# A change to a kernel

A Trainium2 kernel in raw Bass. Each change is traced through the code before it is run; then its result is given, and at the end why.

## The inputs

The reference program's inputs, by name, type and shape:

~~~text
x: float32 [4, 2048, 512]
ctx_1024: float32 [4, 77, 512]
mask_1x1xSxS2_bk0: bool [1, 1, 2048, 77]
L0_xattn_Wq: float32 [512, 512]
L0_xattn_bq: float32 [512]
L0_xattn_Wk: float32 [512, 512]
L0_xattn_bk: float32 [512]
L0_xattn_Wv: float32 [512, 512]
L0_xattn_bv: float32 [512]
L0_xattn_Wo: float32 [512, 512]
L0_xattn_bo: float32 [512]
L0_ffn_w_gate: float32 [1408, 512]
L0_ffn_w_up: float32 [1408, 512]
L0_ffn_w_down: float32 [512, 1408]
~~~

## The kernel

This version passes the check below. Parts that the changes do not touch are left out, as marked.

~~~python
from collections import namedtuple
from contextlib import ExitStack
import concourse.bass as bass
from concourse import mybir
ALU = mybir.AluOpType
ACT = mybir.ActivationFunctionType
AX_X = mybir.AxisListType.X
F32 = mybir.dt.float32
BF16 = mybir.dt.bfloat16
U32 = mybir.dt.uint32
P = 128
BANK = 512
QUAD = 32
FP4_BLOCK = 16
# ... lines 15 to 20 left out
def at_least(eng, sem, value):
    if not isinstance(value, int) or value > 0:
        eng.wait_ge(sem, value)
Job = namedtuple("Job", "name src val sq mag tot res sc nb divided squared done")
class Steps:
    def __init__(self, eng, sem):
        self.eng, self.sem, self.count, self.last = eng, sem, 0, None
    def did(self, instruction, signal=None, value=None):
        if signal is None:
            self.count += 1
            signal, value = self.sem, self.count
# ... lines 32 to 34 left out
    def after(self, step=None):
        signal, value = step or self.last
        self.eng.wait_ge(signal, value)
    def restart(self):
        if self.count:
            self.eng.wait_ge(self.sem, self.count)
            self.eng.sem_clear(self.sem)
        self.count, self.last = 0, None
def xattn_fp4_ffn_kernel(nc, x, ctx, mask, wq, bq, wk, bk, wv, bv, wo, bo, w_gate, w_up, w_down, out):
    BATCH, SEQ, D = x.shape
    KEYS = ctx.shape[1]
    INNER = w_gate.shape[0]
# ... lines 47 to 49 left out
    IC = INNER // P
# ... lines 51 to 55 left out
    VW = DK + 1
    V_LOADS = 16 * KJ * GH
    TILES = BATCH * SEQ // P
    TPB = SEQ // P
    CHUNKS = 4
    CW = INNER // CHUNKS
    HALF = INNER // 2
    SM_SCALE = float(DK) ** -0.5
# ... lines 64 to 71 stand in the diff
    k_scratch = nc.dram_tensor("k_scratch", [BATCH, P, 2 * GROUPS * KEYS], BF16, kind="Internal").ap()
    v_scratch = nc.dram_tensor("v_scratch", [BATCH, KEYS, 2 * D], BF16, kind="Internal").ap()
    x1_scratch = nc.dram_tensor("x1_scratch", [TILES, P, D], F32, kind="Internal").ap()
    with ExitStack() as es:
        def sb(name, shape, dt=F32):
            return es.enter_context(nc.sbuf_tensor(name, shape, dt))
        def sem(name):
            return es.enter_context(nc.semaphore(name))
# ... lines 80 to 87 left out
        down_ps = bank[6]
        q_bank = o_bank = bank[7]
        quarter = [slice(r * DK, (r + 1) * DK) for r in range(GH)]
        wqT = sb("wqT", [P, 2, KC, D], BF16)
        woT = sb("woT", [P, 2, KC, D], BF16)
        wguT = sb("wguT", [P, 2, 2, KC, INNER], BF16)
        wdT = sb("wdT", [P, 2, IC, D], BF16)
        k_cur = sb("k_cur", [P, 2, GROUPS, KEYS], BF16)
        v_cur = sb("v_cur", [P, 2, GROUPS, KJ, VW + 1], BF16)
        ident = sb("ident", [P, P])
        ident_b = sb("ident_b", [P, P], BF16)
        ones_b = sb("ones_b", [3 * QUAD, P], BF16)
        bq_col = sb("bq_col", [P, GROUPS])
        bk_col = sb("bk_col", [P, GROUPS])
        bv_col = sb("bv_col", [P, KC])
        bv_rep = sb("bv_rep", [P, 2, KC, P], BF16)
        bo_all = sb("bo_all", [P, D])
        io_room = sb("io_room", [P, 4, D])
        x_in, xb, xn, out_sb = (io_room[:, n, :] for n in range(4))
        t_room = sb("t_room", [P, 4, 2, KC, P], BF16)
        xnT, qT, oT, xqT = (t_room[:, n] for n in range(4))
        halves = sb("halves", [P, 3, 2, D], BF16)
        xn_h, o_h, xq_h = (halves[:, n] for n in range(3))
        mask_raw = sb("mask_raw", [P, KEYS], mask.dtype)
        mask_b = sb("mask_b", [P, KEYS], BF16)
        neg_max = sb("neg_max", [P, HEADS])
        inv_sum = sb("inv_sum", [P, HEADS])
        probs = sb("probs", [P, HEADS, KW])
        p_h = sb("p_h", [P, 2, 2, KJ, GROUPS // 2 * P], BF16)
# ... lines 117 to 123 stand in the diff
               (("stats", 6), ("mean_var", 2), ("var_eps", 1), ("rstd", 1), ("shift", 1))] for n in range(2)]
        (ln1_stats_sb, ln1_mean_var, ln1_var_eps, ln1_rstd_sb, ln1_shift), \
            (ln2_stats_sb, ln2_mean_var, ln2_var_eps, ln2_rstd_sb, ln2_shift) = ([t[:] for t in tensors] for tensors in ln)
        minus_half = sb("minus_half", [P, 1])
        eps = sb("eps", [P, 1])
        q_room = sb("q_room", [P, 5, D])
        xn2, xv, o_sb, xs, xq = (q_room[:, n, :] for n in range(5))
        x_sc = sb("x_sc", [P, 4, D // FP4_BLOCK])
# ... lines 132 to 141 stand in the diff
        ends = [0]
        for size in (w_size, w_size, c_size, k_size, v_size, w_size):
            ends.append(ends[-1] + size)
# ... lines 145 to 152 left out
            wq_room.bitcast(F32), ph_room[:, 0:w_size].bitcast(F32))]
        wo_bv = q_room[:, 4, :]
        ctx_raw = io_room[0:KEYS, :, :]
# ... lines 156 to 166 stand in the diff
             "bk_ready w_val w_square w_grid w_sum w_sub w_quant w_ps w_hi w_lo").split())
        (mask_ready, xb_ready, ln1_stats, ln1_rstd, xn_ready, xn_hi, xn_lo, q_ps, qT_hi, qT_lo,
         s_ps, s_max, exp_done, p0_hi, p1_hi, p0_lo, p1_lo, pv_done, o_ready, o_hi, o_lo, o_ps, x1_done,
         ln2_stats, ln2_rstd, xn2_ready, xq_val, xq_square, xq_ready, xq_hi, xq_lo) = (
             sem(n) for n in (
# ... lines 172 to 181 stand in the diff
        attention_fills = [weight_fills(0, wkT), [("ctx", kc) for kc in range(KC)], weight_fills(1, wvT),
                           [("keys", g) for g in range(GROUPS)], weight_fills(2, wqT),
                           [("values", b) for b in range(BATCH)], weight_fills(3, woT), []]
# ... lines 185 to 202 left out
        def blocks(t):
            return t.rearrange("p (b k) -> p b k", k=FP4_BLOCK)
        def spread(sc, row, nb):
            return sc[:, row, 0:nb].unsqueeze(2).to_broadcast([P, nb, FP4_BLOCK])
# ... lines 207 to 210 left out
        def tiles(eng, step, gate_up, weights_end):
# ... lines 212 to 214 left out
            with eng.Fori(WOVEN + 1, IC) as i:
# ... lines 216 to 225 left out
        def _(sp):
            def down_rows(i):
                at_least(sp, w_val, 2 * i)
                sp.dma_start(raw[:], w_down[i * P:(i + 1) * P, :]).then_inc(w_loaded, 16)
            def load_keys(b):
                sp.dma_start(k_cur[:].rearrange("p s g k -> p (s g k)"),
                             k_scratch[bass.ds(b, 1)].rearrange("a p w -> (a p) w")).then_inc(k_loaded, 16)
            def load_values(b):
                for j in range(KJ):
                    keys = slice(j * DK, min((j + 1) * DK, KEYS))
                    for r in range(GH):
                        row = r * DK
                        sp.dma_start(v_cur[row:row + keys.stop - keys.start, :, :, j, 0:DK].rearrange("p s g d -> p (s g) d"),
# ... lines 239 to 241 left out
            sp.dma_start(attn_raw[0], wk.rearrange("(n p) k -> p n k", p=P)).then_inc(wk_loaded, 16)
            sp.dma_start(ctx_raw, ctx.rearrange("b k d -> k b d")).then_inc(ctx_loaded, 16)
            sp.dma_start(attn_raw[1], wv.rearrange("(n p) k -> p n k", p=P)).then_inc(wv_loaded, 16)
            down_rows(1)
            sp.dma_start(attn_raw[2], wq.rearrange("(n p) k -> p n k", p=P)).then_inc(wq_loaded, 16)
            sp.dma_start(attn_raw[3], wo.rearrange("(n p) k -> p n k", p=P)).then_inc(wo_loaded, 16)
            sp.dma_start(bo_all[:], bo.rearrange("(a d) -> a d", a=1).to_broadcast([P, D])).then_inc(bo_loaded, 16)
            down_rows(2)
            sp.wait_ge(prep_lo, KEYS_DONE)
            sp.dma_start(k_scratch.rearrange("b p w -> p b w"), k_all.rearrange("p b s g k -> p b (s g k)")).then_inc(kv_stored, 16)
            down_rows(3)
            sp.wait_ge(prep_lo, VALUES_DONE)
            sp.dma_start(v_scratch.rearrange("b p w -> p b w"), v_all.rearrange("p b s d -> p b (s d)")).then_inc(kv_stored, 16)
            def gate_up_rows(i):
                sp.wait_ge(w_val, 2 * i + 2 * KC)
                sp.dma_start(raw[:, 0:D], w_gate[bass.ds(i * P, P), :]).then_inc(w_loaded, 16)
                sp.dma_start(raw[:, D:2 * D], w_up[bass.ds(i * P, P), :]).then_inc(w_loaded, 16)
            gate_up_rows(0)
            sp.dma_start(x_in, x_t[0]).then_inc(x_loaded, 16)
            sp.dma_start(xb, x_t[0]).then_inc(xr_loaded, 16)
            sp.wait_ge(consts_done, 1)
            sp.wait_ge(kv_stored, 32)
            load_keys(0)
            load_values(0)
            sp.wait_ge(k_loaded, 16)
            sp.wait_ge(v_loaded, V_LOADS)
            sp.dma_start(mask_raw[:], mask_t[0]).then_inc(mask_loaded, 16)
            def after(semaphore, value):
                if not isinstance(value, int) or value > 0:
                    sp.wait_ge(semaphore, value)
                    sp.sem_inc(waits_passed, 1)
            def one(dram, t):
                return dram[bass.ds(t, 1)].rearrange("a p d -> (a p) d")
            def transposed(dst, halves, loaded):
                sp.dma_start_transpose(dst, halves).then_inc(loaded, 16)
            def step(n, j, weave=lambda point: None, values=None, keys=None):
# ... lines 278 to 280 left out
                if a is not None:
                    after(o_lo, a + 1)
                    after(o_ps, a)
                    transposed(oT.rearrange("p s k t -> p (s k) t"), o_h.rearrange("p s d -> p (s d)"), oT_loaded)
                if values is not None:
                    after(pv_done, GH * n)
                    load_values(values)
                if m is not None and existing(m + 1) is not None:
                    after(xn_ready, m + 1)
# ... lines 290 to 301 stand in the diff
                    if existing(a + 1) is not None:
                        sp.dma_start(xb, one(x_t, a + 1)).then_inc(xr_loaded, 16)
                if m is not None:
                    after(xn_lo, m + 1)
                    after(q_ps, m)
                    transposed(xnT.rearrange("p s k t -> p (s k) t"), xn_h.rearrange("p s d -> p (s d)"), xnT_loaded)
                def probabilities(pair):
                    after(p_lo[pair], n + 1)
                    after(pv_done, GH * n)
# ... lines 311 to 315 left out
                if keys is not None:
                    after(s_ps, GH * n + GH)
                    load_keys(keys)
                if n is not None:
                    if values is not None:
# ... lines 321 to 329 stand in the diff
                        after(k_loaded, 16 * (keys + 1))
                    sp.dma_start(mask_raw[:], one(mask_t, j + 1 if keys is None else 0)).then_inc(mask_loaded, 16)
                weave("end")
                if a is not None:
# ... lines 334 to 343 stand in the diff
                step(n, n, lambda point: gate_up_rows(next(rows)) if point in points else None)
            for i in range(WOVEN + 2, IC):
                gate_up_rows(i)
# ... lines 347 to 350 left out
            with sp.Fori(5, TPB - 1) as j:
                step(j, j)
            last_of_batch(0)
            with sp.Fori(1, BATCH - 1) as b:
                step(b * TPB, 0, values=b)
                with sp.Fori(1, TPB - 1) as j:
# ... lines 357 to 360 left out
            with sp.Fori(1, TPB - 2) as j:
# ... lines 362 to 364 left out
            sp.wait_ge(out_stored, 16 * TILES)
        @block.gpsimd
        def _(pool):
            own = Steps(pool, pool_step)
# ... lines 369 to 371 left out
            own.after()
            own.did(pool.memset(v_cur[:, HI, :, :, DK], 1.0))
# ... lines 374 to 376 left out
            own.after()
            own.did(pool.affine_select(out=ident[:], in_=ident[:], compare_op=ALU.not_equal, fill=1.0, base=0,
                                       pattern=[[-1, P]], channel_multiplier=1))
            own.after()
            own.did(pool.tensor_copy(ident_b[:], ident[:]), consts_done, 1)
            own.restart()
            def split_bv():
                own.did(pool.tensor_copy(bv_rep[:, HI], bv_col[:].unsqueeze(2).to_broadcast([P, KC, P])))
                own.after()
                own.did(pool.tensor_tensor(bv_rep[:, LO], bv_col[:].unsqueeze(2).to_broadcast([P, KC, P]),
                                           bv_rep[:, HI], ALU.subtract), biases_done, 1)
            def weight_end(half, width, at, *hq_free):
                cols = slice(half * width, (half + 1) * width)
                pool.wait_ge(w_sum, at)
                own.did(pool.tensor_tensor(hs[:, cols], hm[:, cols], hs[:, cols], ALU.subtract), w_sub, at)
                own.after()
# ... lines 393 to 399 stand in the diff
                               *((prep_ps, fills.index(("down", (i - 1, half + 1))) + 1) if i else ()))
                if i == 0:
                    pool.wait_ge(bias_loaded, 16 * 3)
                    split_bv()
            own.restart()
            for half in range(2):
                weight_end(half, D, 2 * KC + half + 1)
            def gate_up(i):
                for half in range(2):
                    weight_end(half, D, 2 * i + 2 * KC + half + 1, w_ps, 2 * i - 1 + half)
            def rsqrt(mean_var, var_eps, rstd, shift, done, value):
                own.did(pool.tensor_tensor(var_eps, mean_var[:, 1:2], eps[:], ALU.add))
                own.after()
                own.did(pool.tensor_tensor(rstd, var_eps, minus_half[:], ALU.pow))
                own.after()
                own.did(pool.tensor_scalar(shift, mean_var[:, 0:1], rstd, -1.0, ALU.mult, ALU.mult), done, value)
# ... lines 416 to 434 left out
        def _(pe):
            pe.wait_ge(consts_done, 1)
            waited = set()
            def split_product(dst, left, right, first=True, last=True):
                for n, (i, j) in enumerate(PRODUCTS):
                    ins = pe.matmul(dst, left(i), right(j), start=first and n == 0,
                                    stop=last and n == len(PRODUCTS) - 1)
                return ins
            for n, (kind, what) in enumerate(fills):
                ps = bank[n % 8]
                at_least(pe, prep_lo, n - 7)
                if kind == "weight":
# ... lines 447 to 450 left out
                    for r in range(KC):
                        ins = pe.transpose(ps[:, r * P:(r + 1) * P],
                                           attn_raw[which][:, r, kc * P:(kc + 1) * P], ident[:])
                elif kind == "ctx":
                    if what == 0:
                        pe.wait_ge(ctx_loaded, 16)
                    for b in range(BATCH):
                        ins = pe.transpose(ps[:, b * KEYS:(b + 1) * KEYS],
                                           ctx_raw[:, b, what * P:(what + 1) * P], ident[0:KEYS, 0:KEYS])
                elif kind == "keys":
                    if what == 0:
                        pe.wait_ge(prep_lo, CTX)
                    for kc in range(KC):
                        ins = split_product(ps[:, 0:BATCH * KEYS],
                                            lambda s: wkT[:, s, kc, what * P:(what + 1) * P],
                                            lambda s: ctxT[:, s, kc, :], kc == 0, kc == KC - 1)
                elif kind == "values":
                    if what == 0:
                        pe.wait_ge(prep_lo, WV)
                    for kc in range(KC):
                        ins = split_product(ps[0:KEYS, :],
                                            lambda s: ctxT[:, s, kc, what * KEYS:(what + 1) * KEYS],
                                            lambda s: wvT[:, s, kc, :], kc == 0, kc == KC - 1)
                elif kind == "down":
                    i, m = what
                    pe.wait_ge(w_quant, 2 * i + (1 if m == 0 else 2))
                    for c, k in enumerate(h_fills[m]):
                        ins = pe.transpose(ps[:, c * P:(c + 1) * P], hq[:, k * P:(k + 1) * P], ident[:])
                else:
                    pe.wait_ge(prep_lo, WO)
                    pe.wait_ge(biases_done, 1)
                    for kc in range(KC):
                        ins = split_product(ps[:], lambda s: bv_rep[:, s, kc, :], lambda s: woT[:, s, kc, :],
                                            kc == 0, kc == KC - 1)
                ins.then_inc(prep_ps, 1)
            pe.wait_ge(prep_lo, len(fills))
            def gate_up(i):
                for half in range(2):
                    pe.wait_ge(w_quant, 2 * i + 2 * KC + half + 1)
                    at_least(pe, w_lo, 2 * i + half - 1)
                    for kc in range(KC):
                        ins = pe.transpose(rows_ps[half][:, kc * P:(kc + 1) * P],
                                           hq[:, half * D + kc * P:half * D + (kc + 1) * P], ident[:])
                    ins.then_inc(w_ps, 1)
            def weights_end():
                pe.wait_ge(w_lo, 2 * IC)
            gate_up(0)
            def step(e, d, f, a, n, m, weave=lambda point: None):
                def gate_up_chunk(c):
                    cols = slice(c * CW, (c + 1) * CW)
                    for kc in range(KC):
                        for i, j in PRODUCTS:
                            for which, ps in ((0, gate_ps[c]), (1, up_ps[c])):
# ... lines 504 to 514 stand in the diff
                    if d is not None:
                        pe.wait_ge(h_done, d * CHUNKS + 3)
                    for g in range(GROUPS):
                        for j in range(KJ):
                            for s, t in PRODUCTS:
                                for rows, ps in zip(quarter, head_ps):
                                    ins = pe.matmul(ps[:, g * VW:(g + 1) * VW], pT[rows, g // 2, s, j, g % 2, :],
                                                    v_cur[rows, t, g, j, 0:VW],
                                                    start=j == 0 and s == t, stop=j == KJ - 1 and s == LO)
                                    if g == GROUPS - 1 and j == KJ - 1 and s == LO:
                                        ins.then_inc(pv_done, 1)
                if n is not None:
                    pe.wait_ge(xnT_loaded, 16 * n + 16)
                    at_least(pe, x1_done, n - 1)
                    for g in range(GROUPS):
                        for kc in range(KC):
                            ins = split_product(q_bank[:, g * P:(g + 1) * P], lambda s: wqT[:, s, kc, g * P:(g + 1) * P],
                                                lambda s: xnT[:, s, kc, :], kc == 0, kc == KC - 1)
                    ins.then_inc(q_ps, 1)
                weave("norm")
                if f is not None:
                    pe.wait_ge(xqT_loaded, 16 * f + 16)
                    at_least(pe, h_done, f * CHUNKS)
                    gate_up_chunk(0)
                if n is not None:
# ... lines 540 to 546 left out
                    for g in range(GROUPS):
                        for s, t in PRODUCTS:
                            for rows, ps in zip(quarter, head_ps):
                                last = g == GROUPS - 1 and s == LO
                                ins = pe.matmul(ps[:, g * KEYS:(g + 1) * KEYS], qT[rows, s, g, :], k_cur[rows, t, g, :],
                                                start=False, stop=last)
                                if last:
                                    ins.then_inc(s_ps, 1)
                weave("scores")
                if a is not None:
                    pe.wait_ge(oT_loaded, 16 * a + 16)
                    for kc in range(KC):
                        ins = split_product(o_bank, lambda s: oT[:, s, kc, :], lambda s: woT[:, s, kc, :],
                                            kc == 0, kc == KC - 1)
                    ins.then_inc(o_ps, 1)
# ... lines 562 to 571 stand in the diff
                        pe.wait_ge(exp_done, 2 * n + 1)
# ... lines 573 to 581 stand in the diff
        def _(act):
            act.dma_start(bq_col[:], bq.rearrange("(g p) -> p g", p=P), allow_slow_non_contiguous=True).then_inc(bias_loaded, 16)
            act.dma_start(bk_col[:], bk.rearrange("(g p) -> p g", p=P), allow_slow_non_contiguous=True).then_inc(bias_loaded, 16)
            act.dma_start(bv_col[:], bv.rearrange("(g p) -> p g", p=P), allow_slow_non_contiguous=True).then_inc(bias_loaded, 16)
            def square(dst, val, ready, ready_at, done):
                act.wait_ge(ready, ready_at)
                act.activation(dst, val, ACT.Square, scale=GRID_SLOPE).then_inc(done, 1)
            def weight_grid(half, width, at):
                cols = slice(half * width, (half + 1) * width)
                square(h_sq[:, cols], hv[:, cols], w_val, at, w_square)
                act.wait_ge(w_square, at)
                at_least(act, w_sub, at - 2)
                act.activation(hm[:, cols], h_sq[:, cols], ACT.Identity, bias=GRID_BASE).then_inc(w_grid, 1)
            n = 0
            for kind, what in plan:
                if kind == "quant":
                    continue
                if kind == "round":
                    for half in range(2):
                        weight_grid(half, HALF, 2 * what + half + 1)
# ... lines 602 to 604 left out
                if kind == "weight":
                    which, dst, kc = what
                    ins = act.activation(dst[:, HI, kc, :], ps[:], ACT.Copy, scale=fill_scale[which])
                elif kind == "ctx":
                    ins = act.copy(ctxT[:, HI, what], ps[:, 0:BATCH * KEYS])
                elif kind == "keys":
                    if what == 0:
                        act.wait_ge(bk_ready, 1)
                    ins = act.activation(k_all[:, :, HI, what, :],
                                         ps[:, 0:BATCH * KEYS].rearrange("p (b k) -> p b k", b=BATCH),
                                         ACT.Identity, bias=bk_col[:, what:what + 1])
                elif kind == "values":
                    ins = act.copy(v_all[:, what, HI], ps[0:KEYS, :])
                elif kind == "down":
                    i, m = what
                    ks = h_fills[m]
                    ins = act.copy(wdT[:, HI, ks.start:ks.stop, i * P:(i + 1) * P],
                                   ps[:, 0:len(ks) * P].rearrange("p (k n) -> p k n", k=len(ks)))
                else:
                    ins = act.copy(wo_bv, ps[:])
                ins.then_inc(prep_hi, 1)
                n += 1
            def gate_up_high(i, half):
                act.wait_ge(w_ps, 2 * i + half + 1)
                act.copy(wguT[:, half, HI, :, bass.ds(i * P, P)],
                         rows_ps[half][:].rearrange("p (k n) -> p k n", k=KC)).then_inc(w_hi, 1)
            def gate_up(i, first=False):
                if not first:
                    gate_up_high(i - 1, 0)
                for half in range(2):
                    weight_grid(half, D, 2 * i + 2 * KC + half + 1)
# ... lines 636 to 638 left out
            def weights_end():
                gate_up_high(IC - 1, 0)
                gate_up_high(IC - 1, 1)
            gate_up(0, first=True)
            def step(e, d, f, a, n, m, weave=lambda point: None):
                def silu_chunk(c):
                    act.wait_ge(gu_ps, f * CHUNKS + (c + 1))
                    at_least(act, h_done, f * CHUNKS + (c - 1))
                    act.activation(silu_g[:, c % 2, :], gate_ps[c][:, 0:CW], ACT.Silu).then_inc(silu_done, 1)
                def exponentials(half, groups):
                    for g in groups:
                        for r in (2 * half, 2 * half + 1):
                            h = g * GH + r
                            ins = act.activation(probs[:, h, 0:KEYS], score_ps[:, r, g, :], ACT.Exp,
                                                 bias=neg_max[:, h:h + 1])
                    return ins
                def probabilities_high(pair):
                    act.wait_ge(exp_done, 2 * n + pair + 1)
                    at_least(act, pT_loaded[pair], 16 * n)
                    act.copy(p_h[:, pair, HI].rearrange("p j (h k) -> p h j k", k=DK),
                             probs[:, 2 * pair * GH:2 * (pair + 1) * GH, :].rearrange("p h (j k) -> p h j k", k=DK))\
                       .then_inc(p_hi[pair], 1)
                if n is not None:
                    act.wait_ge(mask_loaded, 16 * n + 16)
                    at_least(act, s_ps, GH * n)
# ... lines 664 to 666 left out
                if a is not None:
                    act.wait_ge(o_ready, a + 1)
                    at_least(act, oT_loaded, 16 * a)
                    act.copy(o_h[:, HI], o_sb).then_inc(o_hi, 1)
                if n is not None:
                    act.wait_ge(q_ps, n + 1)
                    if isinstance(n, int) and n == 0:
                        act.wait_ge(bias_loaded, 16 * 3)
                    for g in range(GROUPS):
                        ins = act.activation(qT[:, HI, g, :], q_bank[:, g * P:(g + 1) * P], ACT.Identity,
# ... lines 677 to 683 stand in the diff
                    act.activation(xn, x_in, ACT.Identity, bias=ln1_shift, scale=ln1_rstd_sb)\
                       .then_inc(xn_ready, 1)
                    act.wait_ge(xn_ready, m + 1)
                    act.copy(xn_h[:, HI], xn).then_inc(xn_hi, 1)
                if f is not None:
                    silu_chunk(0)
                if n is not None:
                    at_least(act, p1_lo, n)
                    act.wait_ge(s_max, 2 * n + 1)
                    exponentials(0, range(GROUPS))
                    act.wait_ge(s_max, 2 * n + 2)
                    exponentials(1, range(2)).then_inc(exp_done, 1)
# ... lines 696 to 705 stand in the diff
                       .then_inc(xn2_ready, 1)
                if f is not None:
                    silu_chunk(1)
                if n is not None:
                    probabilities_high(1)
# ... lines 711 to 716 stand in the diff
                if a is not None:
                    act.wait_ge(xq_ready, a + 1)
# ... lines 719 to 729 stand in the diff
            own = Steps(dve, dve_step)
            def low(dst, ps, high, signal, value):
                return own.did(dve.tensor_tensor(dst, ps, high, ALU.subtract), signal, value)
# ... lines 733 to 735 left out
            def top(job, source=None):
                if source:
                    dve.wait_ge(*source)
                step_of(job, dve.tensor_reduce(job.sc[:, 0, 0:job.nb], blocks(job.src), AX_X, ALU.max,
                                               apply_absolute_value=True))
            def scale(job):
                own.after(marks[job.name])
                step_of(job, dve.tensor_scalar(job.sc[:, 1, 0:job.nb], job.sc[:, 0, 0:job.nb], 1.0 / 6.0,
                                               SCALE_FLOOR, ALU.mult, ALU.max))
            def result_scale(job):
                own.did(dve.tensor_scalar(job.sc[:, 3, 0:job.nb], job.sc[:, 0, 0:job.nb], 1.0 / 6.0,
                                          SCALE_FLOOR, ALU.mult, ALU.max))
            def inverse(job):
                own.after(marks[job.name])
                step_of(job, dve.reciprocal(job.sc[:, 2, 0:job.nb], job.sc[:, 1, 0:job.nb]))
            def divide(job):
                own.after(marks[job.name])
                step_of(job, dve.scalar_tensor_tensor(blocks(job.val), blocks(job.src), TIES_DOWN, spread(job.sc, 2, job.nb),
                                                      ALU.mult, ALU.mult), job.divided)
            def first_round(job):
                dve.wait_ge(*job.squared)
                step_of(job, dve.scalar_tensor_tensor(job.tot, job.sq, GRID_BASE, job.val, ALU.add, ALU.subtract))
            def second_round(job):
                own.after(marks[job.name])
                step_of(job, dve.scalar_tensor_tensor(job.tot, job.sq, GRID_BASE, job.tot, ALU.add, ALU.subtract))
            def rescale(job):
# ... lines 762 to 773 stand in the diff
                at_least(dve, w_sum, before)
                for step in (top, scale, inverse):
                    for job in jobs:
                        step(job)
                for job in jobs:
                    divide(job)
            def weight_sum(job, before):
                at_least(dve, w_quant, before - 1 + job.name)
                result_scale(job)
                dve.wait_ge(*job.squared)
                own.did(dve.tensor_tensor(job.tot, job.mag, job.val, ALU.subtract), *job.done)
            n = 0
            for kind, what in plan:
                if kind == "quant":
                    dve.wait_ge(w_loaded, 16 * (what + 1))
                    weight_start(weight_jobs(HALF, 2 * what), 2 * what)
                    continue
                if kind == "round":
                    for job in weight_jobs(HALF, 2 * what):
                        weight_sum(job, 2 * what)
                    continue
                if kind == "keys" and what == 0:
                    dve.wait_ge(bias_loaded, 16 * 3)
                    own.did(dve.tensor_scalar(bk_col[:], bk_col[:], SM_SCALE, None, ALU.mult), bk_ready, 1)
                ps = bank[n % 8]
                dve.wait_ge(prep_hi, n + 1)
                if kind == "weight":
                    which, dst, kc = what
                    own.did(dve.scalar_tensor_tensor(dst[:, LO, kc, :], ps[:], fill_scale[which], dst[:, HI, kc, :],
                                                     ALU.mult, ALU.subtract), prep_lo, n + 1)
                elif kind == "ctx":
                    low(ctxT[:, LO, what], ps[:, 0:BATCH * KEYS], ctxT[:, HI, what], prep_lo, n + 1)
                elif kind == "keys":
                    own.did(dve.scalar_tensor_tensor(
                        k_all[:, :, LO, what, :], ps[:, 0:BATCH * KEYS].rearrange("p (b k) -> p b k", b=BATCH),
                        bk_col[:, what:what + 1], k_all[:, :, HI, what, :], ALU.add, ALU.subtract), prep_lo, n + 1)
                elif kind == "values":
                    low(v_all[:, what, LO], ps[0:KEYS, :], v_all[:, what, HI], prep_lo, n + 1)
                elif kind == "down":
                    i, m = what
                    ks, cols = h_fills[m], slice(i * P, (i + 1) * P)
                    low(wdT[:, LO, ks.start:ks.stop, cols],
                        ps[:, 0:len(ks) * P].rearrange("p (k n) -> p k n", k=len(ks)),
                        wdT[:, HI, ks.start:ks.stop, cols], prep_lo, n + 1)
# ... lines 818 to 822 left out
            def gate_up_low(i, half):
                dve.wait_ge(w_hi, 2 * i + half + 1)
                cols = bass.ds(i * P, P)
                low(wguT[:, half, LO, :, cols], rows_ps[half][:].rearrange("p (k n) -> p k n", k=KC),
                    wguT[:, half, HI, :, cols], w_lo, 2 * i + half + 1)
# ... lines 828 to 839 left out
            def weights_end():
                gate_up_low(IC - 1, 0)
                gate_up_low(IC - 1, 1)
# ... lines 843 to 853 stand in the diff
                def first_norm():
                    dve.wait_ge(x_loaded, 16 * m + 16)
                    own.did(dve.bn_stats(ln1_stats_sb, x_in))
                    own.after()
                    own.did(dve.bn_aggr(ln1_mean_var, ln1_stats_sb), ln1_stats, m + 1)
                def q_low():
                    dve.wait_ge(qT_hi, n + 1)
                    for g in range(GROUPS - 1):
                        dve.scalar_tensor_tensor(qT[:, LO, g, :], q_bank[:, g * P:(g + 1) * P], bq_col[:, g:g + 1],
                                                 qT[:, HI, g, :], ALU.add, ALU.subtract)
                    g = GROUPS - 1
                    own.did(dve.scalar_tensor_tensor(qT[:, LO, g, :], q_bank[:, g * P:(g + 1) * P], bq_col[:, g:g + 1],
                                                     qT[:, HI, g, :], ALU.add, ALU.subtract), qT_lo, n + 1)
                def normalised():
                    dve.wait_ge(pv_done, GH * a + GH)
                    own.did(dve.reciprocal(inv_sum[:].rearrange("p (r g) -> p r g", r=GH), pv_ps[:, :, :, DK]))
                    own.after()
                    own.did(dve.tensor_tensor(
                        o_sb.rearrange("p (g r k) -> p r g k", g=GROUPS, r=GH), pv_ps[:, :, :, 0:DK],
                        inv_sum[:].rearrange("p (r g) -> p r g", r=GH).unsqueeze(3).to_broadcast([P, GH, GROUPS, DK]),
                        ALU.mult), o_ready, a + 1)
                def half_low(dst, whole, high_done, low_done, tile):
                    dve.wait_ge(high_done, tile + 1)
                    low(dst[:, LO], whole, dst[:, HI], low_done, tile + 1)
                def h_chunk(c):
                    dve.wait_ge(silu_done, f * CHUNKS + (c + 1))
                    own.did(dve.tensor_tensor(h[:, c * CW:(c + 1) * CW], silu_g[:, c % 2, :],
                                              up_ps[c][:, 0:CW], ALU.mult), h_done, f * CHUNKS + (c + 1))
                def maximum(half):
                    dve.wait_ge(s_ps, GH * n + GH)
                    ranks = slice(2 * half, 2 * half + 2)
                    own.did(dve.tensor_reduce(neg_max[:].rearrange("p (g r) -> p r g", r=GH)[:, ranks, :],
                                              score_ps[:, ranks, :, :], AX_X, ALU.max, negate=True),
                            s_max, 2 * n + half + 1)
                def probabilities_low(pair):
                    dve.wait_ge(p_hi[pair], n + 1)
                    high, whole = (p_h[:, pair, HI].rearrange("p j (h k) -> p h j k", k=DK),
                                   probs[:, 2 * pair * GH:2 * (pair + 1) * GH, :].rearrange("p h (j k) -> p h j k", k=DK))
                    low(p_h[:, pair, LO].rearrange("p j (h k) -> p h j k", k=DK), whole, high, p_lo[pair], n + 1)
                def residual():
                    dve.wait_ge(o_ps, a + 1)
                    at_least(dve, x1_stored, 16 * a)
                    dve.wait_ge(xb_ready, a + 1)
                    own.did(dve.tensor_tensor(x1_new[:], o_bank, xb, ALU.add), x1_done, a + 1)
                def second_norm():
                    dve.wait_ge(x1_done, a + 1)
                    own.did(dve.bn_stats(ln2_stats_sb, x1_new[:]))
                    own.after()
                    own.did(dve.bn_aggr(ln2_mean_var, ln2_stats_sb), ln2_stats, a + 1)
                def tile_out():
                    dve.wait_ge(down_done, e + 1)
                    dve.wait_ge(x1_loaded, 16 * e + 16)
                    at_least(dve, out_stored, 16 * e)
                    own.did(dve.tensor_tensor(out_sb, down_ps, x1_cur[:], ALU.add), out_ready, e + 1)
                def scales(job):
                    scale(job)
                    inverse(job)
                def run(tile, operation, *args):
                    if tile is not None:
                        operation(*args)
# ... lines 914 to 957 stand in the diff
        'L0_xattn_Wv', 'L0_xattn_bv', 'L0_xattn_Wo', 'L0_xattn_bo', 'L0_ffn_w_gate', 'L0_ffn_w_up', 'L0_ffn_w_down']
_OUTS = [((4, 2048, 512), 'float32')]
def kernel(**inputs):
# ... lines 961 to 966 left out
    for name in _INS:
        a = _np.ascontiguousarray(inputs[name])
        arrays[f"in_{name}_dram"] = a
        args.append(nc.dram_tensor(f"in_{name}_dram", a.shape, _mybir.dt.from_np(a.dtype), kind="ExternalInput").ap())
    for i, (shape, dtype) in enumerate(_OUTS):
        dt = _mybir.dt.from_np(_np.dtype(dtype))
        args.append(nc.dram_tensor(f"out_{i}_dram", shape, dt, kind="ExternalOutput").ap())
# ... lines 974 to 977 left out
~~~

## The check

Each version is built for the chip and then run in the instruction-level simulator with its race detector on. The run must end, and the outputs must be finite and agree with the reference within bounds. A version can fail by a data race, a semaphore race, a deadlock, NaN or inf, wrong values, a read of memory that it has not written, or a refusal by the build. The simulator fills memory that was never written with NaN and refuses most reads of bytes that still belong to an earlier tile. The race detector takes semaphore waits and drains, with what follows from them, as order. Queue order serves between TensorE's matmuls and transposes, except in the row-tile case below; on another engine it does not order a compute instruction's write after an earlier compute instruction's read, whatever the distance. It also counts as data races, when nothing orders them, two engines on one PSUM bank and 32-partition quadrant, reads included; two matmuls from different row tiles of one tiling mode into one bank and quadrant; and two Pool instructions in which different Q7 cores both read or both write the same 16 partitions, the cores being counted from each operand's start partition. A wait on an engine's compute instruction covers its earlier compute instructions. Most reads of SBUF or PSUM bytes last written under another tensor's name are refused, padding included.

## Change 1, to the kernel above

~~~diff
--- before.py
+++ after.py
@@ -64,8 +64,6 @@
     HI, LO = 0, 1
     PRODUCTS = [(HI, HI), (HI, LO), (LO, HI)]
     h_fills = [range(c, min(c + 4, IC)) for c in range(0, IC, 4)]
-    H_KS = [range(0, 2 * CW // P), range(2 * CW // P, IC)]
-    H_PARTS = [slice(ks.start * P, ks.stop * P) for ks in H_KS]
     x_t = x.rearrange("b (t p) d -> (b t) p d", p=P)
     out_t = out.rearrange("b (t p) d -> (b t) p d", p=P)
     mask_t = mask.rearrange("a b (t p) k -> (a b t) p k", p=P)
@@ -117,7 +115,7 @@
         ph_room = sb("ph_room", [P, 2 * (GROUPS * KJ + IC) * P], BF16)
         pT = ph_room[:, 0:2 * GROUPS * KJ * P].rearrange("p (a s j g t) -> p a s j g t", a=2, s=2, j=KJ, g=GROUPS // 2)
         hT_room = ph_room[:, 2 * GROUPS * KJ * P:]
-        hT = [hT_room[:, 2 * ks.start * P:2 * ks.stop * P].rearrange("p (s k t) -> p s k t", s=2, k=len(ks)) for ks in H_KS]
+        hT = hT_room.rearrange("p (s k t) -> p s k t", s=2, k=IC)
         x1_new = sb("x1_new", [P, D])
         x1_cur = sb("x1_cur", [P, D])
         ln = [[sb(f"ln{n}_{what}", [P, w]) for what, w in
@@ -132,10 +130,11 @@
         silu_g = sb("silu_g", [P, 2, CW])
         h_room = sb("h_room", [P, 5 * INNER])
         h, hv, hm, hs, hq = (h_room[:, n * INNER:(n + 1) * INNER] for n in range(5))
-        h_h = [hm.bitcast(BF16)[:, 2 * part.start:2 * part.stop].rearrange("p (s w) -> p s w", s=2) for part in H_PARTS]
+        h_h = hm.bitcast(BF16).rearrange("p (s w) -> p s w", s=2)
         h_sq = sb("h_sq", [P, INNER], BF16)
         x_sq = sb("x_sq", [P, D], BF16)
-        h_sc = sb("h_sc", [P, 2, 4, len(H_KS[1]) * P // FP4_BLOCK])
+        h_sc = sb("h_sc", [P, 4, INNER // FP4_BLOCK])
+        w_sc = sb("w_sc", [P, 2, 4, HALF // FP4_BLOCK])
         raw = sb("raw", [P, INNER])
         spare = wguT[:].rearrange("p a b c d -> p (a b c d)")
         w_size, c_size, k_size, v_size = 2 * KC * D, 2 * KC * BATCH * KEYS, BATCH * 2 * GROUPS * KEYS, BATCH * 2 * D
@@ -156,11 +155,11 @@
         assert BATCH == 4 and ends[-1] <= 4 * KC * INNER
         (wk_loaded, ctx_loaded, wv_loaded, wq_loaded, wo_loaded, bias_loaded, bo_loaded, w_loaded,
          kv_stored, k_loaded, v_loaded, x_loaded, xr_loaded, mask_loaded, x1_stored, x1_loaded, out_stored,
-         xnT_loaded, oT_loaded, xqT_loaded, pT0_loaded, pT1_loaded, hA_loaded, hB_loaded, waits_passed) = (
+         xnT_loaded, oT_loaded, xqT_loaded, pT0_loaded, pT1_loaded, hT_loaded, waits_passed) = (
              sem(n) for n in (
                  "wk_loaded ctx_loaded wv_loaded wq_loaded wo_loaded bias_loaded bo_loaded w_loaded "
                  "kv_stored k_loaded v_loaded x_loaded xr_loaded mask_loaded x1_stored x1_loaded out_stored "
-                 "xnT_loaded oT_loaded xqT_loaded pT0_loaded pT1_loaded hA_loaded hB_loaded waits_passed").split())
+                 "xnT_loaded oT_loaded xqT_loaded pT0_loaded pT1_loaded hT_loaded waits_passed").split())
         (consts_done, biases_done, prep_ps, prep_hi, prep_lo,
          bk_ready, w_val, w_square, w_grid, w_sum, w_sub, w_quant, w_ps, w_hi, w_lo) = (sem(n) for n in (
              "consts_done biases_done prep_ps prep_hi prep_lo "
@@ -172,10 +171,10 @@
                  "mask_ready xb_ready ln1_stats ln1_rstd xn_ready xn_hi xn_lo q_ps qT_hi qT_lo "
                  "s_ps s_max exp_done p0_hi p1_hi p0_lo p1_lo pv_done o_ready o_hi o_lo o_ps x1_done "
                  "ln2_stats ln2_rstd xn2_ready xq_val xq_square xq_ready xq_hi xq_lo").split())
-        (gu_ps, silu_done, h_done, hA_val, hA_square, hA_ready, hA_hi, hA_lo, hB_val, hB_square, hB_ready, hB_hi, hB_lo,
-         downA_done, down_done, out_ready, dve_step, pool_step) = (sem(n) for n in (
-             "gu_ps silu_done h_done hA_val hA_square hA_ready hA_hi hA_lo hB_val hB_square hB_ready hB_hi hB_lo "
-             "downA_done down_done out_ready dve_step pool_step").split())
+        (gu_ps, silu_done, h_done, h_val, h_square, h_ready, h_hi, h_lo,
+         down_done, out_ready, dve_step, pool_step) = (sem(n) for n in (
+             "gu_ps silu_done h_done h_val h_square h_ready h_hi h_lo "
+             "down_done out_ready dve_step pool_step").split())
         pT_loaded, p_hi, p_lo = (pT0_loaded, pT1_loaded), (p0_hi, p1_hi), (p0_lo, p1_lo)
         def weight_fills(which, dst):
             return [("weight", (which, dst, kc)) for kc in range(KC)]
@@ -290,12 +289,9 @@
                     sp.dma_start(x_in, one(x_t, m + 1)).then_inc(x_loaded, 16)
                 weave("scores")
                 if e is not None:
-                    after(out_ready, e + 1)
-                    sp.dma_start(one(out_t, e), out_sb).then_inc(out_stored, 16)
-                if d is not None:
-                    after(out_ready, d)
-                    after(x1_stored, 16 * d + 16)
-                    sp.dma_start(x1_cur[:], one(x1_scratch, d)).then_inc(x1_loaded, 16)
+                    after(out_ready, e)
+                    after(x1_stored, 16 * e + 16)
+                    sp.dma_start(x1_cur[:], one(x1_scratch, e)).then_inc(x1_loaded, 16)
                 if a is not None:
                     after(x1_done, a + 1)
                     sp.dma_start(one(x1_scratch, a), x1_new[:]).then_inc(x1_stored, 16)
@@ -321,9 +317,9 @@
                         after(v_loaded, V_LOADS * (values + 1))
                     probabilities(1)
                 if d is not None:
-                    after(hB_lo, d + 1)
+                    after(h_lo, d + 1)
                     after(down_done, d)
-                    transposed(hT[1].rearrange("p s k t -> p (s k) t"), h_h[1].rearrange("p s w -> p (s w)"), hB_loaded)
+                    transposed(hT.rearrange("p s k t -> p (s k) t"), h_h.rearrange("p s w -> p (s w)"), hT_loaded)
                 if n is not None and existing(n + 1) is not None:
                     after(mask_ready, n + 1)
                     if keys is not None:
@@ -334,10 +330,9 @@
                     after(xq_lo, a + 1)
                     after(gu_ps, a * CHUNKS)
                     transposed(xqT.rearrange("p s k t -> p (s k) t"), xq_h.rearrange("p s d -> p (s d)"), xqT_loaded)
-                if f is not None:
-                    after(hA_lo, f + 1)
-                    after(downA_done, f)
-                    transposed(hT[0].rearrange("p s k t -> p (s k) t"), h_h[0].rearrange("p s w -> p (s w)"), hA_loaded)
+                if e is not None:
+                    after(out_ready, e + 1)
+                    sp.dma_start(one(out_t, e), out_sb).then_inc(out_stored, 16)
             rows = iter(range(2, WOVEN + 2))
             gate_up_rows(1)
             for n, points in zip(range(-1, LEAD - 1), WEAVE):
@@ -393,7 +388,7 @@
                 if hq_free:
                     pool.wait_ge(*hq_free)
                 own.did(pool.tensor_tensor(blocks(hq[:, cols]), blocks(hs[:, cols]),
-                                           spread(h_sc[:, half], 3, width // FP4_BLOCK), ALU.mult), w_quant, at)
+                                           spread(w_sc[:, half], 3, width // FP4_BLOCK), ALU.mult), w_quant, at)
             for i in range(KC):
                 for half in range(2):
                     weight_end(half, HALF, 2 * i + half + 1,
@@ -504,11 +499,6 @@
                                 ins = pe.matmul(ps[:, 0:CW], xqT[:, i, kc, :], wguT[:, which, j, kc, cols],
                                                 start=(kc == 0 and i == j), stop=(kc == KC - 1 and i == LO))
                     ins.then_inc(gu_ps, 1)
-                def down_part(part):
-                    for n, k in enumerate(H_KS[part]):
-                        ins = split_product(down_ps, lambda s: hT[part][:, s, n, :], lambda s: wdT[:, s, k, :],
-                                            k == 0, k == IC - 1)
-                    return ins
                 if a is not None:
                     pe.wait_ge(pT0_loaded, 16 * a + 16)
                     pe.wait_ge(pT1_loaded, 16 * a + 16)
@@ -562,10 +552,13 @@
                 if f is not None:
                     pe.wait_ge(h_done, f * CHUNKS + 1)
                     gate_up_chunk(1)
-                if d is not None:
-                    pe.wait_ge(hA_loaded, 16 * d + 16)
-                    at_least(pe, out_ready, d)
-                    down_part(0).then_inc(downA_done, 1)
+                if e is not None:
+                    pe.wait_ge(hT_loaded, 16 * e + 16)
+                    at_least(pe, out_ready, e)
+                    for k in range(IC):
+                        ins = split_product(down_ps, lambda s: hT[:, s, k, :], lambda s: wdT[:, s, k, :],
+                                            k == 0, k == IC - 1)
+                    ins.then_inc(down_done, 1)
                 weave("first")
                 if f is not None:
                     if n is not None:
@@ -573,9 +566,6 @@
                     gate_up_chunk(2)
                     pe.wait_ge(h_done, f * CHUNKS + 2)
                     gate_up_chunk(3)
-                if d is not None:
-                    pe.wait_ge(hB_loaded, 16 * d + 16)
-                    down_part(1).then_inc(down_done, 1)
                 weave("end")
             tiles(pe, step, gate_up, weights_end)
         @block.scalar
@@ -677,7 +667,7 @@
                                              bias=bq_col[:, g:g + 1])
                     ins.then_inc(qT_hi, 1)
                 if d is not None:
-                    square(h_sq[:, H_PARTS[1]], hv[:, H_PARTS[1]], hB_val, d + 1, hB_square)
+                    square(h_sq[:], hv, h_val, d + 1, h_square)
                 if m is not None:
                     act.wait_ge(ln1_rstd, m + 1)
                     at_least(act, xnT_loaded, 16 * m)
@@ -696,10 +686,6 @@
                     probabilities_high(0)
                     exponentials(1, range(2, GROUPS)).then_inc(exp_done, 1)
                 weave("scores")
-                if d is not None:
-                    act.wait_ge(hB_ready, d + 1)
-                    at_least(act, hB_loaded, 16 * d)
-                    act.copy(h_h[1][:, HI], hq[:, H_PARTS[1]]).then_inc(hB_hi, 1)
                 if a is not None:
                     act.wait_ge(ln2_rstd, a + 1)
                     act.activation(xn2, x1_new[:], ACT.Identity, bias=ln2_shift, scale=ln2_rstd_sb)\
@@ -711,6 +697,10 @@
                 weave("first")
                 if a is not None:
                     square(x_sq[:], xv, xq_val, a + 1, xq_square)
+                if d is not None:
+                    act.wait_ge(h_ready, d + 1)
+                    at_least(act, hT_loaded, 16 * d)
+                    act.copy(h_h[:, HI], hq).then_inc(h_hi, 1)
                 if f is not None:
                     silu_chunk(2)
                 weave("end")
@@ -719,11 +709,7 @@
                     at_least(act, xqT_loaded, 16 * a)
                     act.copy(xq_h[:, HI], xq).then_inc(xq_hi, 1)
                 if f is not None:
-                    square(h_sq[:, H_PARTS[0]], hv[:, H_PARTS[0]], hA_val, f + 1, hA_square)
                     silu_chunk(3)
-                    act.wait_ge(hA_ready, f + 1)
-                    at_least(act, hA_loaded, 16 * f)
-                    act.copy(h_h[0][:, HI], hq[:, H_PARTS[0]]).then_inc(hA_hi, 1)
             tiles(act, step, gate_up, weights_end)
         @block.vector
         def _(dve):
@@ -762,12 +748,12 @@
                 own.after(marks[job.name])
                 step_of(job, dve.tensor_tensor(blocks(job.res), blocks(job.tot), spread(job.sc, 1, job.nb), ALU.mult),
                         job.done)
-            def h_room_job(name, src, cols, divided, squared, done):
-                part = [t[:, cols] for t in (src, hv, h_sq, hm, hs, hq)]
-                return Job(name, *part, h_sc[:, name], (cols.stop - cols.start) // FP4_BLOCK,
+            def weight_job(name, cols, divided, squared, done):
+                part = [t[:, cols] for t in (raw, hv, h_sq, hm, hs, hq)]
+                return Job(name, *part, w_sc[:, name], (cols.stop - cols.start) // FP4_BLOCK,
                            divided, squared, done)
             def weight_jobs(width, before):
-                return [h_room_job(s, raw, slice(s * width, (s + 1) * width),
+                return [weight_job(s, slice(s * width, (s + 1) * width),
                                    *((sem, before + (s + 1)) for sem in (w_val, w_grid, w_sum)))
                         for s in range(2)]
             def weight_start(jobs, before):
@@ -843,11 +829,10 @@
                 own.restart()
             gate_up(0, first=True)
             def step(e, d, f, a, n, m, weave=lambda point: None):
-                ha = hb = xj = None
-                if f is not None:
-                    ha = h_room_job(0, h, H_PARTS[0], (hA_val, f + 1), (hA_square, f + 1), (hA_ready, f + 1))
+                hj = xj = None
                 if d is not None:
-                    hb = h_room_job(1, h, H_PARTS[1], (hB_val, d + 1), (hB_square, d + 1), (hB_ready, d + 1))
+                    hj = Job("h", h, hv, h_sq[:], None, hs, hq, h_sc[:], INNER // FP4_BLOCK,
+                             (h_val, d + 1), (h_square, d + 1), (h_ready, d + 1))
                 if a is not None:
                     xj = Job("x", xn2, xv, x_sq[:], None, xs, xq, x_sc[:], D // FP4_BLOCK,
                              (xq_val, a + 1), (xq_square, a + 1), (xq_ready, a + 1))
@@ -914,44 +899,37 @@
                 run(a, normalised)
                 run(m, first_norm)
                 weave("norm")
-                run(d, top, hb, (h_done, d * CHUNKS + 4) if d is not None else None)
+                run(d, top, hj, (h_done, d * CHUNKS + CHUNKS) if d is not None else None)
                 run(a, half_low, o_h, o_sb, o_hi, o_lo, a)
-                run(d, scales, hb)
-                run(d, divide, hb)
+                run(d, scales, hj)
+                run(d, divide, hj)
                 run(n, q_low)
-                run(e, tile_out)
-                run(d, first_round, hb)
+                run(m, half_low, xn_h, xn, xn_hi, xn_lo, m)
+                run(d, first_round, hj)
                 run(f, h_chunk, 0)
                 run(n, maximum, 0)
                 run(n, maximum, 1)
                 weave("scores")
-                run(d, second_round, hb)
                 run(a, residual)
                 run(a, second_norm)
-                run(d, rescale, hb)
-                run(m, half_low, xn_h, xn, xn_hi, xn_lo, m)
+                run(d, second_round, hj)
                 run(n, probabilities_low, 0)
                 weave("first")
                 run(a, top, xj, (xn2_ready, a + 1) if a is not None else None)
                 run(a, scales, xj)
                 run(a, divide, xj)
                 run(f, h_chunk, 1)
+                run(d, rescale, hj)
                 run(n, probabilities_low, 1)
-                run(d, half_low, h_h[1], hq[:, H_PARTS[1]], hB_hi, hB_lo, d)
                 run(a, first_round, xj)
                 run(a, second_round, xj)
                 run(a, rescale, xj)
                 weave("end")
-                run(f, top, ha, (h_done, f * CHUNKS + 2) if f is not None else None)
-                run(f, scales, ha)
-                run(f, divide, ha)
+                run(d, half_low, h_h, hq, h_hi, h_lo, d)
+                run(a, half_low, xq_h, xq, xq_hi, xq_lo, a)
                 run(f, h_chunk, 2)
-                run(a, half_low, xq_h, xq, xq_hi, xq_lo, a)
-                run(f, first_round, ha)
-                run(f, second_round, ha)
-                run(f, rescale, ha)
+                run(e, tile_out)
                 run(f, h_chunk, 3)
-                run(f, half_low, h_h[0], hq[:, H_PARTS[0]], hA_hi, hA_lo, f)
                 own.restart()
             tiles(dve, step, gate_up, weights_end)
 _INS = ['x', 'ctx_1024', 'mask_1x1xSxS2_bk0', 'L0_xattn_Wq', 'L0_xattn_bq', 'L0_xattn_Wk', 'L0_xattn_bk',
~~~

### Trace

1. The hunks in order.
- H_KS and H_PARTS go.
- hT becomes one view of hT_room.
- h_h becomes one [P, 2, INNER] bf16 view of hm; h_sc becomes [P, 4, INNER/16]; w_sc is new.
- The hA_/hB_ semaphores merge into h_val, h_square, h_ready, h_hi, h_lo and hT_loaded; downA_done goes.
- SP: the x1_cur load moves from d to e, the out store moves to the end, and one hT transpose remains.
- Pool: scales come from w_sc.
- PE: the down product runs whole, for e, after chunk 1.
- Act: one square and one h copy, after the xq square.
- DVE: one job hj for d; xn low earlier; tile_out after h_chunk 2.

2. Shapes. hT_room holds 2*IC*P elements, which "p (s k t)" with k=IC fills exactly. h_h has 2*INNER bf16 in hm's INNER fp32 words. The transpose sends column s*INNER+k*128 to block s*IC+k, which is hT[:, s, k], the slice that pairs with wdT[:, s, k, :]. With k==0 and k==IC-1 one group starts and stops once in bank 6. The view is right.

3. Does w_sc cover both weight widths? Preparation uses HALF/16 columns. Gate and up use D/16 = 32. Since `raw[:, D:2 * D]` fits in INNER, HALF >= D. Pool reads row 3 of w_sc, written by result_scale through the weight job under the same name. hj uses h_sc only, rows 0 to 2, each written by top, scale and inverse in the same step.

4. Space. Fills (i-1, half+1) reaching m=2 with four slices per fill put IC at 9 to 12. For IC=11 the scale tensors go from 2*4*6*8*4 = 1536 bytes to 4*88*4 + 2*4*44*4 = 2816, a growth of 1280 bytes. At IC=12 it is 1536 bytes. The full sum cannot be formed from the printed shapes. The growth is small.

5. Pipeline indices. The mapping in tiles() is left out. Old SP code waited out_ready e+1 and then out_ready d for x1_cur, and PE waits h_done d*4+3 before chunk 0 of f waits f*4, which fits e=d-1, d=f-1. Take e=0, d=1, f=2. SP transposed h of tile 0 one step earlier; PE waits hT_loaded 16, runs down 0 and raises down_done to 1; DVE tile_out 0 waits down_done 1 and x1_loaded 16.

6. Can h_chunk(0) of f overwrite h while tile d's divide reads it? DVE order is top, scales, divide, q_low, xn low, first_round, h_chunk 0. first_round waits h_square d+1, and Act's square waits h_val d+1, the divide's increment. That chain closes the write after read without queue order. top waits h_done d*4+4, so all four chunks are in.

7. Are hv, h_sq, hs and hq free for tile d+1? hv is read by Act's square (waited on through h_square) and by first_round, which second_round waits for. h_sq is rewritten after h_val d+2, a later DVE instruction that covers second_round. hs is read by rescale, signalled on h_ready rather than the own count; the next step's scale waits on the next top, which covers it. hq is read by Act's copy, covered by h_hi in half_low, and by half_low itself, covered by that same later wait on top.

8. h_h and hT. Act's copy waits hT_loaded 16*d, so the DMA reading h_h for d-1 is done; DVE's LO half follows h_hi d+1. SP's transpose for d waits h_lo d+1 and down_done d, the latter meaning down for d-1 has read hT. Values: d=0 waits nothing on down_done, d=1 waits 1. Hence transpose d is issued only after Act saw 16*d, and no second transpose can feed that wait. The Trainium skill's DMA page warns that two DMAs in flight on one semaphore can satisfy a wait early; that is excluded here.

9. x1_cur. SP waits out_ready e before reloading, so tile_out e-1 has read it. x1_stored 16*e+16 could be met by mixed increments only if two stores overlap; residual waits x1_stored 16*a before x1_done a+1, and the store follows x1_done, so stores are serial. x1_loaded is serial through tile_out. out_sb: tile_out waits out_stored 16*e, store e waits out_ready e+1. Closed for 0, a middle tile and the last, with SP's final wait at 16*TILES.

10. Bank 6. PE waits out_ready e before down e, so DVE's read for e-1 is finished; DVE reads after down_done e+1. The other banks keep their h_done waits: chunk 1 at +1, chunk 3 at +2, PV at d*4+3. h_chunk order is still 0 to 3. Bank mapping is left out, but no removed line carried a wait on those banks other than hA_loaded and hB_loaded, which concerned hT.

11. Deadlock, tracing one full step. DVE's early xn low needs xn_hi, which Act gives after the h square (needs divide, already issued) and ln1_rstd (needs first_norm, issued first). Act's h copy needs rescale, which DVE runs after h_chunk 1; Act did silu 1 before it. Act's square of xv before that copy needs DVE's divide of xj, issued before h_chunk 1. DVE's h low needs h_hi, issued before silu 2.
SP's h transpose waits that low. Nothing before it on DVE needs a later SP transfer: o_ps uses oT issued early, x1_new and xb come from earlier work. DVE xq low needs Act past silu 2, so PE chunk 2, after down e, whose hT was loaded in the previous step. tile_out needs x1_loaded, which SP issued before its h wait. SP's xq transpose waits gu_ps a*4, i.e. chunk 3 of f, which needs h_done f*4+2, given by h_chunk 1. No cycle.

12. Weight hand-over. hm, hq and hs are last used by Pool and PE for weights. w_quant, w_ps, w_hi and w_lo chain these to Act and DVE before the first hj writes. The moved Act write into h_h follows h_ready from DVE. Ordered.

13. Engine legality. Pool still touches SBUF only, DVE takes one PSUM input in tile_out, and the transposing DMAs stay on one SP stream, each 2-byte into SBUF. xn low moved earlier reads xn after xn_hi; Act's next xn write waits ln1_rstd, which follows a later DVE bn_aggr.

14. Weighing. No fault has been found. The riskiest new access is h_chunk 0 writing h while tile d is being quantised, closed by `dve.wait_ge(*job.squared)` in first_round. What remains uncertain is the hidden tile mapping and the space total. The forecast is a pass.

Verdict before the run: it passes the check (chance of passing: 88 in 100).

### Result

The version passed the check. It also gave the right result on a Trainium2 chip.

## Why change 1 passed

A near version failed with a data race:

~~~text
RaceCondition: Single-core race (core 0)
READ(h_room) without proper synchronization with prior op WRITE(h_room) which is DVE instruction #2651, but this READ is only synchronized with DVE instructions through #2648.
Prior Instruction I-6518 : DVE TensorTensor wait:S[silu_done]>=251 out=[dt.float32@h_room_set+704:[[7040, 128], [1, 352]]] in=[dt.float32@silu_g_set:[[704, 128], [1, 352]], dt.float32@psum_set+1536:[[4096, 128], [1, 352]]] op=AluOpType.mult  update:S[h_done]++1
[cut]
~~~

From that version to this one:

~~~diff
--- before.py
+++ after.py
@@ -900,5 +900,5 @@
                 run(m, first_norm)
                 weave("norm")
-                run(d, top, hj)
+                run(d, top, hj, (h_done, d * CHUNKS + CHUNKS) if d is not None else None)
                 run(a, half_low, o_h, o_sb, o_hi, o_lo, a)
                 run(d, scales, hj)
~~~

The easiest place to break is the first DVE instruction of the merged job. `top` for tile d reads all of `h`, which `h_chunk` 0 to 3 wrote on the same engine one step earlier. Those writes signal `h_done`. They do not add to `dve_step`, so `own.restart()` at the step's end covers only those queued before the last counted instruction, and chunks 2 and 3 come after it. The line that keeps the read right is `run(d, top, hj, (h_done, d * CHUNKS + CHUNKS) if d is not None else None)`, which waits for all four chunks.

The near version has `run(d, top, hj)` there. Its message names a DVE multiply that waits for `silu_done` 251 = 62*4+3, so it is chunk 2 of tile 62. It writes at offset 704 = 2*352 of `h_room`. The reader is covered only through DVE #2648, and the write is #2651. The printed part of the message does not name the reader, but the only line that differs is the wait of `top`, and the `own.after` in `scale` right after it would cover the chunks for any later reader. In most steps `own.after()` in `normalised` or `first_norm`, both queued before `top`, covers the chunks already. With f = d+1 and a = f+1 (the mapping in `tiles` is left out), d = 62 of 64 tiles leaves both a and m without a tile, so neither runs and only the `h_done` wait is left. The kept line waits there for 62*4+4 = 252, one increment past that chunk's 251.

The rule comes from the message and the check: DVE queue order does not order this read after the write. The Trainium skill's VectorE page agrees for the chip, since the DRAIN does not make a same-engine read-after-write safe. The next write of `h`, by `h_chunk` 0, follows `divide` through `h_val`, Act's square and the `h_square` wait in `first_round`.

The trace in hindsight. The forecast was right. Step 6 decided it: "top waits h_done d*4+4, so all four chunks are in" is the wait that the near version lacks. Step 14 ranked the later overwrite by `h_chunk` 0 as the riskiest access; the near run shows the read in `top` to be exposed too, in a step where neither `normalised` nor `first_norm` runs, and step 6 had closed both.

Step 4's 1536 and 2816 bytes hold, and the message's 352 columns give INNER 1408 and IC 11, the case it worked first.

Steps 5 and 10 rested on the left-out tile and bank mapping, step 12 partly on left-out weight lines, and step 4 could form no space total. The pass settles the build's space and finds no race or deadlock in the simulator. The chip run separately gave right values.

To carry over. When split DVE jobs are merged so that one reduction reads a whole buffer, check that its wait reaches the last chunk's own semaphore value; queue order does not cover the read, and a step counter that those chunk writes do not increment covers it only if the counted instruction waited on comes after the last chunk, in every step, the draining ones included.
